# A change to a kernel

A Trainium2 kernel in raw Bass. Each change is traced through the code before it is run; then its result is given, and at the end why.

## The inputs

From the reference program:

~~~python
kernel_name = 'mk_flamingo_gated_d4_seqx_r8_6dfb48'
~~~

The reference program's inputs, by name, type and shape:

~~~text
x: float32 [4, 512, 128]
ctx_1024: float32 [4, 77, 128]
mask_Bx1xSxS2_if1: int32 [4, 1, 512, 77]
mask_BxS2_bk0: bool [4, 77]
g_xattn: float32 [4]
g_ffn: float32 [4]
L0_xattn_qkv_w: float32 [384, 128]
L0_xattn_qkv_b: float32 [384]
L0_xattn_sa_out_w: float32 [128, 128]
L0_xattn_sa_out_b: float32 [128]
L0_xattn_in_proj_w: float32 [384, 128]
L0_xattn_in_proj_b: float32 [384]
L0_xattn_mha_out_w: float32 [128, 128]
L0_xattn_mha_out_b: float32 [128]
L0_xattn_lin1_w: float32 [512, 128]
L0_xattn_lin1_b: float32 [512]
L0_xattn_lin2_w: float32 [128, 512]
L0_xattn_lin2_b: float32 [128]
L0_xattn_ln1_g: float32 [128]
L0_xattn_ln1_b: float32 [128]
L0_xattn_ln2_g: float32 [128]
L0_xattn_ln2_b: float32 [128]
L0_xattn_ln3_g: float32 [128]
L0_xattn_ln3_b: float32 [128]
L0_ffn_gate_w: float32 [16, 128]
L0_ffn_gate_b: float32 [16]
L0_ffn_We1: float32 [16, 128, 64]
L0_ffn_be1: float32 [16, 64]
L0_ffn_We2: float32 [16, 64, 128]
L0_ffn_be2: float32 [16, 128]
L0_ffn_We3: float32 [16, 128, 64]
L0_ffn_be3: float32 [16, 64]
L0_ffn_ws1: float32 [128, 128]
L0_ffn_bs1: float32 [128]
L0_ffn_ws2: float32 [128, 128]
L0_ffn_bs2: float32 [128]
L0_ffn_ws3: float32 [128, 128]
L0_ffn_bs3: float32 [128]
L1_xattn_Wv: float32 [8, 8]
L1_xattn_Wk: float32 [8, 8]
L1_xattn_Wq: float32 [8, 8]
L1_xattn_Wo: float32 [128, 128]
L1_xattn_bo: float32 [128]
L1_ffn_gate_w: float32 [8, 128]
L1_ffn_gate_b: float32 [8]
L1_ffn_W1: float32 [8, 128, 512]
L1_ffn_b1: float32 [8, 512]
L1_ffn_W2: float32 [8, 512, 128]
L1_ffn_b2: float32 [8, 128]
L2_xattn_ln_x_w: float32 [128]
L2_xattn_ln_x_b: float32 [128]
L2_xattn_ln_l_w: float32 [128]
L2_xattn_ln_l_b: float32 [128]
L2_xattn_Wq: float32 [128, 512]
L2_xattn_Wkv: float32 [128, 1024]
L2_xattn_q_scale: float32 [64]
L2_xattn_k_scale: float32 [64]
L2_xattn_Wo: float32 [512, 128]
L2_xattn_ln_o_w: float32 [128]
L2_xattn_ln_o_b: float32 [128]
L2_ffn_gate_w: float32 [8, 128]
L2_ffn_expert_bias: float32 [8]
L2_ffn_w1: float32 [8, 128, 352]
L2_ffn_w2: float32 [8, 352, 128]
L2_ffn_w3: float32 [8, 128, 352]
L3_xattn_Wq1: float32 [128, 128]
L3_xattn_Wk1: float32 [128, 128]
L3_xattn_Wv1: float32 [128, 128]
L3_xattn_Wq2: float32 [128, 128]
L3_xattn_Wk2: float32 [128, 128]
L3_xattn_Wv2: float32 [128, 128]
L3_xattn_fc1_w: float32 [128, 128]
L3_xattn_fc1_b: float32 [128]
L3_xattn_fc2_w: float32 [128, 128]
L3_xattn_fc2_b: float32 [128]
L3_xattn_ln1_g: float32 [128]
L3_xattn_ln1_b: float32 [128]
L3_xattn_ln2_g: float32 [128]
L3_xattn_ln2_b: float32 [128]
L3_xattn_ln3_g: float32 [128]
L3_xattn_ln3_b: float32 [128]
L3_ffn_W_fc: float32 [512, 128]
L3_ffn_b_fc: float32 [512]
L3_ffn_A_fc: float32 [16, 128]
L3_ffn_B_fc: float32 [512, 16]
L3_ffn_W_proj: float32 [128, 512]
L3_ffn_b_proj: float32 [128]
L3_ffn_A_proj: float32 [16, 512]
L3_ffn_B_proj: float32 [128, 16]
~~~

## The kernel

This version passes the check below. Parts that the changes do not touch are left out, as marked.

~~~python
from contextlib import ExitStack
import concourse.bass as bass
from concourse import mybir
F32 = mybir.dt.float32
I32 = mybir.dt.int32
U8 = mybir.dt.uint8
ALU = mybir.AluOpType
ACT = mybir.ActivationFunctionType
AX = mybir.AxisListType
P = 128
B, T, S2 = 4, 512, 77
NT = T // P
J = 2
PASSES = B // J
# ... lines 15 to 22 left out
          + ["l3_q1", "l3_k1", "l3_v1", "l3_q2", "l3_k2", "l3_v2", "l3_f1", "l3_f2"]
          + [f"l3_up{c}" for c in range(4)] + [f"l3_down{c}" for c in range(4)])
COLS = (["l0_bv", "l0_bo", "l0_bq", "l0_bk", "l0_bmv", "l0_bmo"] + [f"l0_bup{c}" for c in range(4)]
        + ["l0_bdown", "ln1_g", "ln1_b", "ln2_g", "ln2_b", "ln3_g", "ln3_b"]
        + [f"be1_{p}" for p in range(8)] + [f"be3_{p}" for p in range(8)] + ["bs1", "bs3", "bs2"]
        + ["l1_bo"] + [f"l1_b1_{e}_{c}" for e in range(8) for c in range(4)] + [f"l1_b2_{e}" for e in range(8)]
        + ["l2_xg", "l2_xb", "l2_lg", "l2_lb", "l2_og", "l2_ob", "l2_qs", "l2_ks"]
        + ["l3_b1", "l3_b2", "l3_n1g", "l3_n1b", "l3_n2g", "l3_n2b", "l3_n3g", "l3_n3b"]
        + [f"l3_bfc{c}" for c in range(4)] + ["l3_bproj"])
CONSTS = {"ident": 128, "upto": 128, "ones": 128, "causal": 128, "heads16": 8, "heads8": 16,
          "halves": 2, "first16": 16, "first8": 8, "first4": 4, "keys": 512}
NORMS = ["l0_in", "l0_1", "l0_2", "l0_3", "l0_moe", "l1_in", "l1_moe", "l2_in", "l2_lat", "l2_out", "l2_moe",
         "l3_in", "l3_1", "l3_2", "l3_3", "l3_ffn"]
def starts(widths):
    out, at = {}, 0
    for name, w in widths.items():
        out[name] = (at, at + w)
        at += w
    return out, at
CONST_AT, CONST_N = starts(CONSTS)
class Order:
    def __init__(self, *names):
        self.names = list(names)
# ... lines 46 to 52 stand in the diff
        def sem(name):
            return ctx.enter_context(nc.semaphore(name))
        psum = ctx.enter_context(nc.psum_tensor("psum", [P, 8, 512], F32))
        def bank(j, k):
            return psum[:, 4 * j + k, :]
        blocks_sb = sb("blocks_sb", [P, len(BLOCKS), P])
        cols_sb = sb("cols_sb", [P, len(COLS)])
        rows_sb = sb("rows_sb", [P, 32])
        consts_sb = sb("consts_sb", [P, CONST_N])
        pair_sel_sb = sb("pair_sel_sb", [16, 8 * P])
        gate16_sb = sb("gate16_sb", [P, 16])
        l1_gate_sb = sb("l1_gate_sb", [P, 8])
        l2_gate_sb = sb("l2_gate_sb", [P, 8])
        be2_sb = sb("be2_sb", [16, P])
        we1_sb = sb("we1_sb", [P, 16, 64])
        we3_sb = sb("we3_sb", [P, 16, 64])
        we2_sb = sb("we2_sb", [P, 8, P])
        HID = w1.shape[2]
        l1w1_sb = sb("l1w1_sb", [P, 8, 512])
        l1w2_sb = sb("l1w2_sb", [P, 8, 4, P])
        l2w1_sb = sb("l2w1_sb", [P, 8, HID])
        l2w3_sb = sb("l2w3_sb", [P, 8, HID])
        l2w2_sb = sb("l2w2_sb", [P, 8, 3, P])
        gates_sb = sb("gates_sb", [P, 8])
        tg_sb = sb("tg_sb", [P, 8])
# ... lines 78 to 83 left out
        def col(name):
            i = COLS.index(name)
            return cols_sb[:, i:i + 1]
        def const(name):
            a, b = CONST_AT[name]
            return consts_sb[:, a:b]
        ident = const("ident")
        def expert_pick(e):
            return ident[0:8, e:e + 1].to_broadcast([8, P])
        def pair_pick(p):
            return pair_sel_sb[:, p * P:(p + 1) * P]
        XT = [sb(f"XT{j}", [P, T]) for j in range(J)]
        FA = [sb(f"FA{j}", [P, T]) for j in range(J)]
        FB = [sb(f"FB{j}", [P, T]) for j in range(J)]
        FC = [sb(f"FC{j}", [P, T]) for j in range(J)]
        XN = [sb(f"XN{j}", [P, NT, P]) for j in range(J)]
        ctxT = [sb(f"ctxT{j}", [P, S2]) for j in range(J)]
        stats = [sb(f"stats{j}", [P, NT, 6]) for j in range(J)]
        mv = [sb(f"mv{j}", [P, NT, 2]) for j in range(J)]
        var = [sb(f"var{j}", [P, NT]) for j in range(J)]
        rstd = [sb(f"rstd{j}", [P, NT]) for j in range(J)]
        arena = sb("arena", [P, 15104])
        used = [0]
        def take(n, rows_=P):
            a = arena[0:rows_, used[0]:used[0] + n]
            used[0] += n
            assert used[0] <= 15104, used[0]
# ... lines 111 to 117 stand in the diff
        inputs = sem("inputs")
        outputs = sem("outputs")
        chain_d = sem("vector_chain")
        chain_a = sem("scalar_chain")
        chain_p = sem("pool_chain")
        pass_done = sem("pass_done")
        cleared = sem("cleared")
        setup_done = sem("setup_done")
        setup_pe = sem("setup_pe")
        setup_act = sem("setup_act")
        setup_pool = sem("setup_pool")
        per_pass = []
        def psem(name):
            per_pass.append(sem(name))
            return per_pass[-1]
        norm_in = psem("norm_in")
        norm_var = psem("norm_var")
        norm_rstd = psem("norm_rstd")
        norm_xn = psem("norm_xn")
        norm_out = psem("norm_out")
        norm_T = psem("norm_T")
        norm = Order(*NORMS)
# ... lines 140 to 160 left out
        def dve_norm(dve, ch, name):
            for j in range(J):
                dve.wait_ge(norm_in, norm(name, j))
                for t in range(NT):
                    ch.tag(nc.vector.bn_stats(stats[j][:, t, :], bank(j, 3)[:, t * P:(t + 1) * P]))
                ch.settle()
                for t in range(NT):
                    ch.tag(nc.vector.bn_aggr(mv[j][:, t, :], stats[j][:, t, :]))
                ch.settle()
                nc.vector.tensor_scalar(var[j][:, :], mv[j][:, :, 1], EPS, None, ALU.add).then_inc(norm_var, 1)
            for j in range(J):
                dve.wait_ge(norm_rstd, norm(name, j))
                for t in range(NT):
                    last = nc.vector.tensor_scalar(XN[j][:, t, :], bank(j, 3)[:, t * P:(t + 1) * P],
                                                   mv[j][:, t, 0:1], rstd[j][:, t:t + 1],
                                                   ALU.subtract, ALU.mult)
                last.then_inc(norm_xn, 1)
        def pool_norm(pool, name):
            for j in range(J):
                pool.wait_ge(norm_var, norm(name, j))
                nc.gpsimd.tensor_tensor(rstd[j][:, :], var[j][:, :], half_sb[:, 0:NT], ALU.pow)\
                    .then_inc(norm_rstd, 1)
        def act_norm(act, name, dst, g=None, b=None):
            for j in range(J):
# ... lines 185 to 187 left out
                else:
                    ins = nc.scalar.activation(dst[j][:, :], bank(j, 2), ACT.Identity, bias=col(b), scale=col(g))
# ... lines 190 to 221 left out
        mask_in = [m.bitcast(I32) for m in blocked]
# ... lines 223 to 234 left out
        def att_pe(pe, layer, Q):
# ... lines 236 to 256 left out
            def outputs_of(g, part):
                j, t, half = units[2 * g]
                pe.wait_ge(att_moved, base + 2 * g + 2)
                for h in range(part * HU // 2, (part + 1) * HU // 2):
# ... lines 261 to 272 left out
            for part in range(2):
                outputs_of(len(units) // 2 - 1, part)
# ... lines 275 to 310 left out
            centre(1)
            for n in range(len(units)):
                u = base + n
                dve.wait_ge(att_exps, u + 1)
                ch.link(nc.vector.tensor_reduce(row_sum[u % 3], by_head(weights[u % 3]), AX.X, ALU.add))
                if n >= 3:
                    dve.wait_ge(att_normed, u - 2)
                nc.vector.reciprocal(row_inv[u % 3], row_sum[u % 3]).then_inc(att_inv, 1)
                if n + 2 < len(units):
                    centre(n + 2)
        def att_pool(pool, layer):
            for u in range(att_base[layer], att_base[layer] + len(att_units[layer])):
                pool.wait_ge(att_inv, u + 1)
                w = by_head(weights[u % 3])
                nc.gpsimd.tensor_tensor(w, w, row_inv[u % 3].unsqueeze(2).to_broadcast([P, HU, S2]), ALU.mult)\
                    .then_inc(att_normed, 1)
        def att_halves(layer):
            return att_base[layer] + len(att_units[layer])
        x_new = psem("x_new")
        x_blk = Order("l0_attn", "l0_moe", "l1_attn", "l1_moe", "l2_attn", "l2_moe", "l3_attn", "l3_ffn")
        l0_prod = psem("l0_prod")
        l0_p = Order("kv", "v", "sa", "q", "mo", "up", "down")
        l0_act = psem("l0_act")
        l0_a = Order("k", "v", "q", "ca", "up", "y")
        l0_dve = psem("l0_dve")
        l0_d = Order("kv", "r1", "r2", "r3")
        used[0] = 0
# ... lines 338 to 344 stand in the diff
                nc.tensor.matmul(bank(j, 1)[0:S2, 0:P], ctxT[j][:, :], blk("l0_mv"), start=True, stop=True)\
                    .then_inc(l0_prod, 1)
            for j in range(J):
                pe_norm_out(pe, "l0_in", j)
            for j in range(J):
                pe.wait_ge(norm_T, norm("l0_in", j))
                nc.tensor.matmul(bank(j, 3), blk("l0_v"), FA[j][:, :], start=True, stop=True).then_inc(l0_prod, 1)
            for j in range(J):
                pe.wait_ge(l0_act, l0_a("v", j))
                nc.tensor.matmul(bank(j, 2), blk("l0_sa"), FB[j][:, :], start=True, stop=True).then_inc(l0_prod, 1)
            for j in range(J):
                pe.wait_ge(l0_dve, l0_d("r1", j))
                pe_norm_in(pe, "l0_1", j, FC[j][:, :])
            for j in range(J):
                pe_norm_out(pe, "l0_1", j)
            for j in range(J):
                pe.wait_ge(norm_T, norm("l0_1", j))
                nc.tensor.matmul(bank(j, 3), blk("l0_q"), FA[j][:, :], start=True, stop=True).then_inc(l0_prod, 1)
            pe.wait_ge(l0_act, l0_a("q", J - 1))
            pe.wait_ge(l0_dve, l0_d("kv", J - 1))
            att_pe(pe, "l0", FB)
            for j in range(J):
                pe.wait_ge(l0_act, l0_a("ca", j))
                nc.tensor.matmul(bank(j, 2), blk("l0_mo"), FC[j][:, :], start=True, stop=True).then_inc(l0_prod, 1)
            for j in range(J):
                pe.wait_ge(l0_dve, l0_d("r2", j))
                pe_norm_in(pe, "l0_2", j, FB[j][:, :])
            for j in range(J):
                pe_norm_out(pe, "l0_2", j)
            for j in range(J):
# ... lines 375 to 377 left out
                last.then_inc(l0_prod, 1)
            for j in range(J):
# ... lines 380 to 383 left out
                last.then_inc(l0_prod, 1)
            for j in range(J):
                pe.wait_ge(l0_dve, l0_d("r3", j))
                pe_norm_in(pe, "l0_3", j, FB[j][:, :])
            for j in range(J):
                pe_norm_out(pe, "l0_3", j)
        def l0_attn_act(act):
            for j in range(J):
                act.wait_ge(l0_prod, l0_p("kv", j))
                nc.scalar.activation(k_feat[j], bank(j, 0)[:, 0:S2], ACT.Identity, bias=col("l0_bk"))\
                    .then_inc(l0_act, 1)
            act_norm(act, "l0_in", FA)
            for j in range(J):
                act.wait_ge(l0_prod, l0_p("v", j))
                nc.scalar.activation(FB[j][:, :], bank(j, 3), ACT.Identity, bias=col("l0_bv")).then_inc(l0_act, 1)
            act_norm(act, "l0_1", FA, "ln1_g", "ln1_b")
            for j in range(J):
                act.wait_ge(l0_prod, l0_p("q", j))
                nc.scalar.activation(FB[j][:, :], bank(j, 3), ACT.Identity, bias=col("l0_bq")).then_inc(l0_act, 1)
            att_act(act, "l0", 0.25)
            for j in range(J):
                act.wait_ge(att_pv, att_halves("l0"))
                nc.scalar.activation(FC[j][:, :], psum[:, 6 + j, :], ACT.Identity, bias=col("l0_bmv")).then_inc(l0_act, 1)
            act_norm(act, "l0_2", FA, "ln2_g", "ln2_b")
            for j in range(J):
                act.wait_ge(l0_prod, l0_p("up", j))
                for c in range(4):
                    last = nc.scalar.activation(hidden[j][:, c * T:(c + 1) * T], bank(j, c), ACT.Relu,
                                                bias=col(f"l0_bup{c}"))
                last.then_inc(l0_act, 1)
            act_norm(act, "l0_3", FA, "ln3_g", "ln3_b")
        def l0_attn_dve(dve, ch):
            for j in range(J):
                dve.wait_ge(l0_act, l0_a("k", j))
                dve.wait_ge(att_zeros, 1)
                ch.tag(nc.vector.tensor_copy(head_blocks(j, 16), bank(j, 1)[0:S2, 0:P].rearrange("p (h d) -> p h d", d=16)))
                nc.vector.tensor_tensor(k_heads[j][:, 0:HU * S2].rearrange("p (h s) -> p h s", s=S2),
                                        k_feat[j].unsqueeze(1).to_broadcast([P, HU, S2]),
                                        const("heads16").unsqueeze(2).to_broadcast([P, HU, S2]), ALU.mult)\
                    .then_inc(l0_dve, 1)
            dve_norm(dve, ch, "l0_in")
            for j in range(J):
                dve.wait_ge(l0_prod, l0_p("sa", j))
                nc.vector.scalar_tensor_tensor(FC[j][:, :], bank(j, 2), col("l0_bo"), FA[j][:, :],
                                               ALU.add, ALU.add).then_inc(l0_dve, 1)
            dve_norm(dve, ch, "l0_1")
            att_dve(dve, ch, "l0")
            for j in range(J):
                dve.wait_ge(l0_prod, l0_p("mo", j))
                nc.vector.scalar_tensor_tensor(FB[j][:, :], bank(j, 2), col("l0_bmo"), FA[j][:, :],
                                               ALU.add, ALU.add).then_inc(l0_dve, 1)
            dve_norm(dve, ch, "l0_2")
            for j in range(J):
                dve.wait_ge(l0_prod, l0_p("down", j))
                nc.vector.scalar_tensor_tensor(FB[j][:, :], bank(j, 0), col("l0_bdown"), FA[j][:, :],
                                               ALU.add, ALU.add).then_inc(l0_dve, 1)
            dve_norm(dve, ch, "l0_3")
            for j in range(J):
                dve.wait_ge(norm_T, norm("l0_3", j))
                nc.vector.scalar_tensor_tensor(XT[j][:, :], FA[j][:, :], tg_sb[:, 0:1], XT[j][:, :],
                                               ALU.mult, ALU.add).then_inc(x_new, 1)
        def l0_attn_pool(pool):
            for j in range(J):
                last = nc.gpsimd.memset(v_heads[j], 0.0)
            last.then_inc(att_zeros, 1)
            pool_norm(pool, "l0_in")
            pool_norm(pool, "l0_1")
            att_pool(pool, "l0")
            pool_norm(pool, "l0_2")
            pool_norm(pool, "l0_3")
        route_e = psem("route_e")
        route_x = psem("route_x")
        route = Order("l0", "l1", "l2")
        logit = [sb(f"logit{j}", [P, NT, 16]) for j in range(J)]
        score = [sb(f"score{j}", [P, NT, 16]) for j in range(J)]
        chosen = [sb(f"chosen{j}", [P, 2, NT, 16]) for j in range(J)]
        combine = [sb(f"combine{j}", [P, NT, 16]) for j in range(J)]
        route_max = [sb(f"route_max{j}", [P, NT]) for j in range(J)]
        def route_exp(act, name):
            for j in range(J):
                act.wait_ge(route_e, route(name, j))
                n = 16 if name == "l0" else 8
                nc.scalar.activation(logit[j][:, :, 0:n], logit[j][:, :, 0:n], ACT.Exp).then_inc(route_x, 1)
        def route_centre(ch, name, j, logits, n, bias=None):
            l, wide = logit[j][:, :, 0:n], [P, NT, n]
            if bias is not None:
                ch.link(nc.vector.tensor_tensor(l, logits, bias.unsqueeze(1).to_broadcast(wide), ALU.add))
                logits = l
            ch.link(nc.vector.tensor_reduce(route_max[j][:, :], logits, AX.X, ALU.max))
            nc.vector.tensor_tensor(l, logits, route_max[j][:, :].unsqueeze(2).to_broadcast(wide), ALU.subtract)\
                .then_inc(route_e, 1)
# ... lines 475 to 505 left out
        l0m_p = Order("gate", "turn", "y")
# ... lines 507 to 514 left out
        def l0_moe_pe(pe):
            for j in range(J):
                pe.wait_ge(x_new, x_blk("l0_attn", j))
                pe_norm_in(pe, "l0_moe", j, XT[j][:, :])
            for j in range(J):
                pe_norm_out(pe, "l0_moe", j)
            pe.wait_ge(loaded_l0_moe, 16 * len(L0_MOE_LOADS))
            for j in range(J):
                pe.wait_ge(norm_T, norm("l0_moe", j))
# ... lines 524 to 551 left out
        def l0_moe_act(act):
            act_norm(act, "l0_moe", FA)
# ... lines 554 to 557 left out
            for u, (p, j) in enumerate(l0m_units):
# ... lines 559 to 561 left out
                nc.scalar.activation(m0_gate[j], bank(j, 0), ACT.Silu,
                                     bias=col(f"be1_{p}" if p < PAIRS else "bs1")).then_inc(l0m_silu, 1)
            for j in range(J):
                act.wait_ge(l0m_back, len(l0m_units) - J + j + 1)
                nc.scalar.activation(FB[j][:, :], bank(j, 3), ACT.Identity, bias=col("bs2")).then_inc(l0m_y, 1)
        def l0_moe_dve(dve, ch):
            dve_norm(dve, ch, "l0_moe")
# ... lines 569 to 595 left out
            for u, (p, j) in enumerate(l0m_units):
# ... lines 597 to 600 left out
                ins = nc.vector.scalar_tensor_tensor(mid, bank(j, 1), col(f"be3_{p}" if p < PAIRS else "bs3"),
# ... lines 602 to 606 left out
            for j in range(J):
                dve.wait_ge(l0m_y, j + 1)
                nc.vector.scalar_tensor_tensor(XT[j][:, :], FB[j][:, :], tg_sb[:, 4:5], XT[j][:, :],
                                               ALU.mult, ALU.add).then_inc(x_new, 1)
        def l0_moe_pool(pool):
            pool_norm(pool, "l0_moe")
        l1_prod = psem("l1_prod")
        l1_p = Order("kv", "q", "o")
        l1_act = psem("l1_act")
        l1_a = Order("k", "q", "ca", "y")
        l1_dve = psem("l1_dve")
        def l1_attn_pe(pe):
            for j in range(J):
                pe.wait_ge(x_new, x_blk("l0_moe", j))
                pe_norm_in(pe, "l1_in", j, XT[j][:, :])
            pe.wait_ge(loaded_later, 16 * len(LATER_LOADS))
            for j in range(J):
                nc.tensor.matmul(bank(j, 0)[:, 0:S2], blk("l1_k"), ctxT[j][:, :], start=True, stop=True)
                nc.tensor.matmul(bank(j, 1)[0:S2, 0:P], ctxT[j][:, :], blk("l1_v"), start=True, stop=True)\
# ... lines 626 to 633 left out
            att_pe(pe, "l1", FB)
            for j in range(J):
                pe.wait_ge(l1_act, l1_a("ca", j))
                nc.tensor.matmul(bank(j, 2), blk("l1_o"), FC[j][:, :], start=True, stop=True).then_inc(l1_prod, 1)
        def l1_attn_act(act):
            for j in range(J):
                act.wait_ge(l1_prod, l1_p("kv", j))
                nc.scalar.activation(k_feat[j], bank(j, 0)[:, 0:S2], ACT.Copy).then_inc(l1_act, 1)
            act_norm(act, "l1_in", FA)
            for j in range(J):
                act.wait_ge(l1_prod, l1_p("q", j))
                nc.scalar.activation(FB[j][:, :], bank(j, 3), ACT.Copy).then_inc(l1_act, 1)
            att_act(act, "l1", 1.0 / float(P) ** 0.5)
            for j in range(J):
                act.wait_ge(att_pv, att_halves("l1"))
                nc.scalar.activation(FC[j][:, :], psum[:, 6 + j, :], ACT.Copy).then_inc(l1_act, 1)
            for j in range(J):
                act.wait_ge(l1_prod, l1_p("o", j))
                nc.scalar.activation(FA[j][:, :], bank(j, 2), ACT.Identity, bias=col("l1_bo")).then_inc(l1_act, 1)
        def l1_attn_dve(dve, ch):
            for j in range(J):
# ... lines 655 to 657 left out
                ch.tag(nc.vector.tensor_scalar(blocked[j], mask_in[j], 0.0, -1e20, ALU.is_equal, ALU.mult))
# ... lines 659 to 662 left out
            dve_norm(dve, ch, "l1_in")
            att_dve(dve, ch, "l1")
            for j in range(J):
                dve.wait_ge(l1_act, l1_a("y", j))
                nc.vector.scalar_tensor_tensor(XT[j][:, :], FA[j][:, :], tg_sb[:, 1:2], XT[j][:, :],
                                               ALU.mult, ALU.add).then_inc(x_new, 1)
        def l1_attn_pool(pool):
            pool.wait_ge(x_new, x_blk("l0_moe", J - 1))
# ... lines 671 to 673 left out
            pool_norm(pool, "l1_in")
# ... lines 675 to 677 left out
        l1m_p = Order("gate", "count", "turn")
        l1m_route = psem("l1m_route")
        l1m_r = Order("chosen", "combine")
# ... lines 681 to 690 left out
        def l1_moe_pe(pe):
            for j in range(J):
                pe.wait_ge(x_new, x_blk("l1_attn", j))
                pe_norm_in(pe, "l1_moe", j, XT[j][:, :])
            for j in range(J):
                pe_norm_out(pe, "l1_moe", j)
            for j in range(J):
                pe.wait_ge(norm_T, norm("l1_moe", j))
# ... lines 699 to 737 left out
        def l1_moe_act(act):
            act_norm(act, "l1_moe", FA)
# ... lines 740 to 743 left out
            for u, (e, j) in enumerate(e8_units):
# ... lines 745 to 748 left out
                for c in range(4):
                    nc.scalar.activation(m1_hid[u % 2][:, c * T:(c + 1) * T], psum[:, c, :], ACT.Relu,
                                         bias=col(f"l1_b1_{e}_{c}"))
                nc.scalar.activation(m1_w[u % 2], psum[:, 4 + u % 2, :], ACT.Copy).then_inc(l1m_act, 1)
        def l1_moe_dve(dve, ch):
            dve_norm(dve, ch, "l1_moe")
# ... lines 755 to 778 left out
            for u, (e, j) in enumerate(e8_units):
# ... lines 780 to 782 left out
                dst = FB[j][:, :] if e == 0 else m1_part[u % 2]
                ins = nc.vector.scalar_tensor_tensor(dst, psum[:, 6 + u % 2, :], col(f"l1_b2_{e}"), m1_w[u % 2],
                                                     ALU.add, ALU.mult)
                if e > 0:
                    ch.link(ins)
                    ins = nc.vector.tensor_tensor(FB[j][:, :], FB[j][:, :], m1_part[u % 2], ALU.add)
                ins.then_inc(l1m_sum, 1)
            for j in range(J):
                dve.wait_ge(l1m_sum, len(e8_units))
                nc.vector.scalar_tensor_tensor(XT[j][:, :], FB[j][:, :], tg_sb[:, 5:6], XT[j][:, :],
                                               ALU.mult, ALU.add).then_inc(x_new, 1)
        def l1_moe_pool(pool):
            pool_norm(pool, "l1_moe")
# ... lines 796 to 856 left out
        def l2_attn_pe(pe):
            for j in range(J):
                pe.wait_ge(x_new, x_blk("l1_moe", j))
                pe_norm_in(pe, "l2_in", j, XT[j][:, :])
            for j in range(J):
                pe_norm_out(pe, "l2_in", j)
            for j in range(J):
                pe.wait_ge(cn_xn, j + 1)
                nc.tensor.transpose(bank(j, 1)[:, 0:S2], ctx_tok[j][:, :], ident[0:S2, 0:S2]).then_inc(cn_out, 1)
# ... lines 866 to 870 left out
            for j in range(J):
# ... lines 872 to 875 left out
                for t in range(NT):
                    nc.tensor.matmul(psum[:, t, :], FB[j][:, t * P:(t + 1) * P], blk4("l2_q0"),
# ... lines 878 to 885 left out
                for c in range(4):
                    if c >= 2:
                        pe.wait_ge(l2_kact, 4 * j + c - 1)
                    nc.tensor.matmul(psum[:, 4 + c % 2, :], blk(f"l2_k{c}"), FB[j][:, :], start=True, stop=True)
# ... lines 890 to 896 left out
                for kc in range(KC):
                    if kc >= 2:
                        pe.wait_ge(l2_vw, KC * j + kc - 1)
                    lhs = FB[j][:, key_cols(kc)] if kc < 4 else kv_ctx[j][:, :]
# ... lines 901 to 942 left out
        def l2_attn_act(act):
            act_norm(act, "l2_in", FA)
            for j in range(J):
                act.wait_ge(cn_out, j + 1)
                nc.scalar.activation(kv_ctx[j][:, :], bank(j, 1)[:, 0:S2], ACT.Identity, bias=col("l2_xb"),
                                     scale=col("l2_xg")).then_inc(cn_T, 1)
            act_norm(act, "l2_lat", FB, "l2_lg", "l2_lb")
# ... lines 950 to 977 left out
            act_norm(act, "l2_out", FB, "l2_og", "l2_ob")
        def l2_attn_dve(dve, ch):
            for j in range(J):
                ch.link(nc.vector.bn_stats(ctx_stats[j][:, :], ctx_tok[j][:, :]))
                ch.link(nc.vector.bn_aggr(ctx_mv[j][:, :], ctx_stats[j][:, :]))
                ch.tag(nc.vector.tensor_scalar(shift_ctx[j][:, :], key_ok[j][:, :], 0.0, LOW, ALU.is_equal, ALU.mult))
# ... lines 984 to 986 left out
            for j in range(J):
                dve.wait_ge(cn_rstd, j + 1)
                nc.vector.tensor_scalar(ctx_tok[j][:, :], ctx_tok[j][:, :], ctx_mv[j][:, 0:1], ctx_rstd[j][:, :],
                                        ALU.subtract, ALU.mult).then_inc(cn_xn, 1)
            dve_norm(dve, ch, "l2_in")
            dve_norm(dve, ch, "l2_lat")
# ... lines 993 to 1034 left out
            dve_norm(dve, ch, "l2_out")
            for j in range(J):
                dve.wait_ge(norm_T, norm("l2_out", j))
                nc.vector.scalar_tensor_tensor(XT[j][:, :], FB[j][:, :], tg_sb[:, 2:3], XT[j][:, :],
                                               ALU.mult, ALU.add).then_inc(x_new, 1)
        def l2_attn_pool(pool):
# ... lines 1041 to 1044 left out
            pool_norm(pool, "l2_in")
            pool.wait_ge(x_new, x_blk("l1_moe", J - 1))
            ones = v_wide.rearrange("p k (h two) n -> p (k h) (two n)", two=2)[:, :, HD:HD + P]
            nc.gpsimd.memset(ones, 1.0).then_inc(l2_ones, 1)
            pool_norm(pool, "l2_lat")
            half = half_sb[:, 0:8]
            for j in range(J):
# ... lines 1052 to 1057 left out
                nc.gpsimd.tensor_tensor(k_inv[0:S2, 4, :], k_len[0:S2, 4, :], half[0:S2], ALU.pow)\
                    .then_inc(chain_p, 1)
                nc.gpsimd.tensor_tensor(k_inv[:, 0:4, :], k_len[:, 0:4, :], half.unsqueeze(1).to_broadcast([P, 4, 8]),
                                        ALU.pow).then_inc(l2_kinv, 1)
            pool_norm(pool, "l2_out")
        HC = 3
        l2m_prod = psem("l2m_prod")
        l2m_p = Order("gate", "turn")
# ... lines 1066 to 1079 left out
        def l2_moe_pe(pe):
            for j in range(J):
                pe.wait_ge(x_new, x_blk("l2_attn", j))
                pe_norm_in(pe, "l2_moe", j, XT[j][:, :])
            for j in range(J):
                pe_norm_out(pe, "l2_moe", j)
            for j in range(J):
                pe.wait_ge(norm_T, norm("l2_moe", j))
# ... lines 1088 to 1128 left out
        def l2_moe_act(act):
            act_norm(act, "l2_moe", FA)
# ... lines 1131 to 1140 left out
        def l2_moe_dve(dve, ch):
            dve_norm(dve, ch, "l2_moe")
# ... lines 1143 to 1172 left out
            for j in range(J):
                dve.wait_ge(l2m_back, units * HC)
                nc.vector.scalar_tensor_tensor(XT[j][:, :], psum[:, 6 + j, :], tg_sb[:, 6:7], XT[j][:, :],
                                               ALU.mult, ALU.add).then_inc(x_new, 1)
        def l2_moe_pool(pool):
            pool_norm(pool, "l2_moe")
        INV_SQRT8 = 1.0 / 8.0 ** 0.5
        l3_prod = psem("l3_prod")
        l3_p = Order("qkv", "row", "qk2", "s2", "turn2", "z2", "f1", "f2")
        l3_act = psem("l3_act")
        l3_a = Order("qk", "qk2", "exp2", "turn2", "f1")
        l3_dve = psem("l3_dve")
        l3_d = Order("v", "pad", "r1", "v2", "e2", "w2", "r2", "r3")
# ... lines 1186 to 1206 left out
        def l3_attn_pe(pe):
            for j in range(J):
                pe.wait_ge(x_new, x_blk("l2_moe", j))
                pe_norm_in(pe, "l3_in", j, XT[j][:, :])
# ... lines 1211 to 1220 left out
            for j in range(J):
                pe.wait_ge(l3_act, l3_a("qk", j))
                nc.tensor.matmul(bank(j, 2), FB[j][:, 0:1].to_broadcast([P, P]), FC[j][:, :],
                                 start=True, stop=True).then_inc(l3_prod, 1)
            def scores(u):
# ... lines 1226 to 1229 left out
                nc.tensor.matmul(psum[:, u % 2, 0:k], FB[j][:, t * P:k], FC[j][:, 0:k], start=True, stop=True)\
# ... lines 1231 to 1254 left out
            for j in range(J):
                pe.wait_ge(l3_dve, l3_d("r1", j))
                if j == 0:
                    pe.wait_ge(s3_move, len(s3_units))
                pe_norm_in(pe, "l3_1", j, FB[j][:, :])
            for j in range(J):
                pe_norm_out(pe, "l3_1", j)
            for j in range(J):
                pe.wait_ge(norm_T, norm("l3_1", j))
                nc.tensor.matmul(bank(j, 0), blk("l3_q2"), FA[j][:, :], start=True, stop=True)
                nc.tensor.matmul(bank(j, 1)[:, 0:S2], blk("l3_k2"), ctxT[j][:, :], start=True, stop=True)
                nc.tensor.matmul(bank(j, 1)[0:S2, P:2 * P], ctxT[j][:, :], blk("l3_v2"), start=True, stop=True)\
                    .then_inc(l3_prod, 1)
            for j in range(J):
                pe.wait_ge(l3_act, l3_a("qk2", j))
                nc.tensor.matmul(bank(j, 2)[:, 0:S2], FB[j][:, 0:1].to_broadcast([P, P]), k2[j],
                                 start=True, stop=True)
                for t in range(NT):
                    last = nc.tensor.matmul(bank(j, 3)[:, t * S2:(t + 1) * S2], FB[j][:, t * P:(t + 1) * P], k2[j],
# ... lines 1274 to 1283 left out
            for j in range(J):
                pe.wait_ge(l3_dve, l3_d("r2", j))
                pe_norm_in(pe, "l3_2", j, FB[j][:, :])
# ... lines 1287 to 1291 left out
            for j in range(J):
                pe.wait_ge(l3_act, l3_a("f1", j))
                nc.tensor.matmul(bank(j, 1), blk("l3_f2"), FC[j][:, :], start=True, stop=True).then_inc(l3_prod, 1)
            for j in range(J):
                pe.wait_ge(l3_dve, l3_d("r3", j))
                pe_norm_in(pe, "l3_3", j, FB[j][:, :])
            for j in range(J):
                pe_norm_out(pe, "l3_3", j)
        def l3_attn_act(act):
            act_norm(act, "l3_in", FA)
            for j in range(J):
                act.wait_ge(l3_prod, l3_p("qkv", j))
                nc.scalar.activation(FB[j][:, :], bank(j, 0), ACT.Copy)
                nc.scalar.activation(FC[j][:, :], bank(j, 1), ACT.Copy).then_inc(l3_act, 1)
# ... lines 1306 to 1314 left out
            for j in range(J):
                act.wait_ge(l3_prod, l3_p("qk2", j))
                nc.scalar.activation(FB[j][:, :], bank(j, 0), ACT.Copy)
# ... lines 1318 to 1325 left out
            for j in range(J):
                act.wait_ge(l3_prod, l3_p("f1", j))
                nc.scalar.activation(FC[j][:, :], bank(j, 0), ACT.Relu, bias=col("l3_b1")).then_inc(l3_act, 1)
# ... lines 1329 to 1336 left out
        def l3_attn_dve(dve, ch):
# ... lines 1338 to 1341 left out
            dve_norm(dve, ch, "l3_in")
# ... lines 1343 to 1369 left out
            for j in range(J):
                dve.wait_ge(s3_z, NT * (j + 1))
                nc.vector.tensor_tensor(FB[j][:, :], psum[:, 4 + j, :], FA[j][:, :], ALU.add).then_inc(l3_dve, 1)
            dve_norm(dve, ch, "l3_1")
# ... lines 1374 to 1391 left out
            for j in range(J):
                dve.wait_ge(l3_prod, l3_p("z2", j))
                nc.vector.tensor_tensor(FB[j][:, :], bank(j, 1), FA[j][:, :], ALU.add).then_inc(l3_dve, 1)
            dve_norm(dve, ch, "l3_2")
            for j in range(J):
                dve.wait_ge(l3_prod, l3_p("f2", j))
                nc.vector.scalar_tensor_tensor(FB[j][:, :], bank(j, 1), col("l3_b2"), FA[j][:, :],
                                               ALU.add, ALU.add).then_inc(l3_dve, 1)
            dve_norm(dve, ch, "l3_3")
            for j in range(J):
                dve.wait_ge(norm_T, norm("l3_3", j))
                nc.vector.scalar_tensor_tensor(XT[j][:, :], FA[j][:, :], tg_sb[:, 3:4], XT[j][:, :],
                                               ALU.mult, ALU.add).then_inc(x_new, 1)
        def l3_attn_pool(pool):
            for name in ("l3_in", "l3_1", "l3_2", "l3_3"):
                pool_norm(pool, name)
        l3f_prod = psem("l3f_prod")
        l3f_p = Order("up", "down")
        l3f_act = psem("l3f_act")
        l3f_a = Order("up", "y")
        used[0] = 0
        hidden3 = [take(4 * T) for _ in range(J)]
        def l3_ffn_pe(pe):
            for j in range(J):
                pe.wait_ge(x_new, x_blk("l3_attn", j))
                pe_norm_in(pe, "l3_ffn", j, XT[j][:, :])
            for j in range(J):
                pe_norm_out(pe, "l3_ffn", j)
            for j in range(J):
                pe.wait_ge(norm_T, norm("l3_ffn", j))
                for c in range(4):
                    last = nc.tensor.matmul(bank(j, c), blk(f"l3_up{c}"), FA[j][:, :], start=True, stop=True)
                last.then_inc(l3f_prod, 1)
            for j in range(J):
                pe.wait_ge(l3f_act, l3f_a("up", j))
                for c in range(4):
                    last = nc.tensor.matmul(bank(j, 0), blk(f"l3_down{c}"), hidden3[j][:, c * T:(c + 1) * T],
                                            start=(c == 0), stop=(c == 3))
                last.then_inc(l3f_prod, 1)
        def l3_ffn_act(act):
            act_norm(act, "l3_ffn", FA)
            for j in range(J):
                act.wait_ge(l3f_prod, l3f_p("up", j))
                for c in range(4):
                    last = nc.scalar.activation(hidden3[j][:, c * T:(c + 1) * T], bank(j, c), ACT.Gelu,
                                                bias=col(f"l3_bfc{c}"))
                last.then_inc(l3f_act, 1)
            for j in range(J):
                act.wait_ge(l3f_prod, l3f_p("down", j))
                nc.scalar.activation(FB[j][:, :], bank(j, 0), ACT.Identity, bias=col("l3_bproj")).then_inc(l3f_act, 1)
        def l3_ffn_dve(dve, ch):
# ... lines 1443 to 1449 stand in the diff
        quant_most = sem("quant_most")
        quant_all = sem("quant_all")
        quant_lora = sem("quant_lora")
        quant = sb("quant", [P, 2, 4])
        ROUND = 1.5 * 2.0 ** 23
        def quant_w(n):
            return blk4(("l3_up0", "l3_down0")[n])
        def quant_pe(pe):
            nc.tensor.matmul(psum[:, 0, :], lora_sb[:, 0, 0:P], lora_sb[:, 1, 0:512], start=True, stop=True)
            for c in range(4):
                last = nc.tensor.matmul(psum[:, 1, c * P:(c + 1) * P], lora_sb[:, 0, P + c * P:2 * P + c * P],
                                        lora_sb[:, 1, 512:512 + P], start=True, stop=True)
            last.then_inc(quant_lora, 1)
        def quant_pool(pool):
            pool.wait_ge(quant_most, 2)
            for n in range(2):
                nc.gpsimd.partition_all_reduce(quant[:, n, 1:2], quant[:, n, 0:1], P, bass.bass_isa.ReduceOp.max)\
                    .then_inc(quant_all, 1)
        def quant_most_dve():
            for n in range(2):
                nc.vector.tensor_reduce(quant[:, n, 0:1], quant_w(n), AX.X, ALU.max, apply_absolute_value=True)\
                    .then_inc(quant_most, 1)
# ... lines 1472 to 1487 left out
            on_both(lambda n: nc.vector.tensor_tensor(r[n], r[n], w[n], ALU.subtract))
            on_both(lambda n: nc.vector.tensor_tensor(w[n], w[n], r[n], ALU.add))
            dve.wait_ge(quant_lora, 1)
            on_both(lambda n: nc.vector.scalar_tensor_tensor(w[n], psum[:, n, :], 2.0, w[n], ALU.mult, ALU.add))
        INPUT_DMAS = 5 * J
        L0_LAST, L3_FIRST = BLOCKS.index("l1_q"), BLOCKS.index("l3_up0")
        FIRST_LOADS = [
            (gates_sb[:, :], gates), (cols_sb[:, :], cols), (rows_sb[:, :], rows), (consts_sb[:, :], consts),
            (blocks_sb[:, L3_FIRST:, :], blocks[:, L3_FIRST:, :]),
            (lora_sb[:, 0, 0:P], A_fc), (lora_sb[:, 1, 0:512], B_fc),
            (lora_sb[:, 0, P:P + 512], A_proj), (lora_sb[:, 1, 512:512 + P], B_proj),
            (blocks_sb[:, 0:L0_LAST, :], blocks[:, 0:L0_LAST, :])]
        L0_MOE_LOADS = [
            (pair_sel_sb[:, :], pair_sel), (gate16_sb[:, :], gate16), (be2_sb[:, :], be2),
            (we1_sb[:, :, :], We1.rearrange("e d i -> d e i")), (we3_sb[:, :, :], We3.rearrange("e d i -> d e i")),
            (we2_sb[:, :, :], We2.rearrange("(p two) i d -> (two i) p d", two=2))]
        LATER_LOADS = [
            (blocks_sb[:, L0_LAST:L3_FIRST, :], blocks[:, L0_LAST:L3_FIRST, :]),
            (l1_gate_sb[:, :], l1_gate), (l2_gate_sb[:, :], l2_gate),
            (l1w1_sb[:, :, :], W1.rearrange("e d f -> d e f"))] + [
            (l1w2_sb[:, e:e + 4, :, :], W2[e:e + 4].rearrange("e (c p) d -> p e c d", p=P)) for e in (0, 4)] + [
            (l2w1_sb[:, :, :], w1.rearrange("e d f -> d e f")), (l2w3_sb[:, :, :], w3.rearrange("e d f -> d e f"))] + [
# ... lines 1510 to 1518 stand in the diff
        POOL_PARTS = [l0_attn_pool, l0_moe_pool, l1_attn_pool, l1_moe_pool, l2_attn_pool, l2_moe_pool, l3_attn_pool, l3_ffn_pool]
        block = ctx.enter_context(nc.Block())
        def pass_end(eng, i):
            eng.sem_inc(pass_done, 1)
            eng.wait_ge(cleared, i + 1)
        @block.sync
        def _(sp):
            def load(dst, src):
# ... lines 1527 to 1550 stand in the diff
            ch = Chain(pool, setup_pool)
            ch.tag(nc.gpsimd.memset(half_sb[:, :], -0.5))
            ch.tag(nc.gpsimd.memset(carry_sb[:, :], 0.0))
            pool.wait_ge(setup_done, 1)
            ch.tag(nc.gpsimd.partition_all_reduce(qk_most[:, :], qk_scale[:, :], P, bass.bass_isa.ReduceOp.absmax))
# ... lines 1556 to 1562 stand in the diff
        def _(pe):
            pe.wait_ge(loaded, 16 * len(FIRST_LOADS))
# ... lines 1565 to 1571 stand in the diff
        def _(act):
            act.wait_ge(loaded, 16 * len(FIRST_LOADS))
            nc.scalar.activation(tg_sb[:, :], gates_sb[:, :], ACT.Tanh).then_inc(setup_act, 1)
            for dst, src in L0_MOE_LOADS:
                nc.scalar.dma_start(dst, src).then_inc(loaded_l0_moe, 16)
# ... lines 1577 to 1583 stand in the diff
        def _(dve):
            ch = Chain(dve, chain_d)
            dve.wait_ge(loaded, 16 * len(FIRST_LOADS))
            quant_most_dve()
            nc.vector.tensor_tensor(qk_scale[:, :], col("l2_qs"), col("l2_ks"), ALU.mult).then_inc(setup_done, 1)
            dve.wait_ge(setup_pool, 3)
            nc.vector.tensor_scalar(shift[:, :], qk_most[:, :], -8.0, None, ALU.mult).then_inc(setup_done, 1)
            dve.wait_ge(setup_done, 2)
            qc = Chain(dve, quant_step)
            quant_dve(dve, qc)
# ... lines 1594 to 1600 stand in the diff
    return [a[:, i * P:(i + 1) * P] for i in range(a.shape[1] // P)]
def _stack_blocks(np, i):
    def per_head(w):
        a = np.zeros((P, P), w.dtype)
        for h in range(16):
            a[8 * h:8 * h + 8, 8 * h:8 * h + 8] = w.T
        return a
    qkv, inp = i["L0_xattn_qkv_w"], i["L0_xattn_in_proj_w"]
    out = [qkv[256:384].T, i["L0_xattn_sa_out_w"].T, inp[0:128].T, inp[128:256].T, inp[256:384].T,
           i["L0_xattn_mha_out_w"].T]
    out += _square(i["L0_xattn_lin1_w"].T)
    out += [i["L0_xattn_lin2_w"].T[c * P:(c + 1) * P] for c in range(4)]
    out += [i["L0_ffn_ws1"], i["L0_ffn_ws3"], i["L0_ffn_ws2"]]
    out += [per_head(i["L1_xattn_Wq"]), per_head(i["L1_xattn_Wk"]), per_head(i["L1_xattn_Wv"]), i["L1_xattn_Wo"].T]
    out += _square(i["L2_xattn_Wq"]) + _square(i["L2_xattn_Wkv"])
    out += [i["L2_xattn_Wo"][c * P:(c + 1) * P] for c in range(4)]
    out += [i[f"L3_xattn_{n}"] for n in ("Wq1", "Wk1", "Wv1", "Wq2", "Wk2", "Wv2", "fc1_w", "fc2_w")]
    out += _square(i["L3_ffn_W_fc"].T)
    out += [i["L3_ffn_W_proj"].T[c * P:(c + 1) * P] for c in range(4)]
    assert len(out) == len(BLOCKS)
    return np.ascontiguousarray(np.stack(out, axis=1))
def _stack_cols(np, i):
    qkv_b, in_b = i["L0_xattn_qkv_b"], i["L0_xattn_in_proj_b"]
# ... lines 1624 to 1648 left out
def kernel(**inputs):
# ... lines 1650 to 1652 left out
    i = {k: np.asarray(v) for k, v in inputs.items()}
    consts, pair_sel = _constants(np)
    laid = {
        "x": i["x"].transpose(0, 2, 1),
        "ctx_t": i["ctx_1024"].transpose(0, 2, 1), "ctx_k": i["ctx_1024"],
        "attn_mask": i["mask_Bx1xSxS2_if1"], "key_mask": i["mask_BxS2_bk0"],
# ... lines 1659 to 1666 left out
        "A_fc": i["L3_ffn_A_fc"], "B_fc": i["L3_ffn_B_fc"].T, "A_proj": i["L3_ffn_A_proj"],
        "B_proj": i["L3_ffn_B_proj"].T,
# ... lines 1669 to 1679 left out
~~~

## The check

Each version is built for the chip and then run in the instruction-level simulator with its race detector on. The run must end, and the outputs must be finite and agree with the reference within bounds. A version can fail by a data race, a semaphore race, a deadlock, NaN or inf, wrong values, a read of memory that it has not written, or a refusal by the build. The simulator fills memory that was never written with NaN and refuses most reads of bytes that still belong to an earlier tile.

## Change 1, to the kernel above

~~~diff
--- before.py
+++ after.py
@@ -46,7 +46,7 @@
     def __call__(self, name, j):
         return self.names.index(name) * J + j + 1
 def flamingo_kernel(nc, x, ctx_t, ctx_k, attn_mask, key_mask, gates, blocks, cols, rows, consts, pair_sel, gate16, be2, l1_gate, l2_gate, We1, We2, We3, W1, W2, w1, w2, w3,
-                    A_fc, B_fc, A_proj, B_proj, out, stop=99):
+                    A_fc, B_fc, A_proj, B_proj, out):
     with ExitStack() as ctx:
         def sb(name, shape, dt=F32):
             return ctx.enter_context(nc.sbuf_tensor(name, shape, dt))
@@ -111,7 +111,6 @@
             return a
         ctx_tok = [sb(f"ctx_tok{j}", [S2, P]) for j in range(J)]
         key_ok = [sb(f"key_ok{j}", [S2, 1], U8) for j in range(J)]
-        step = sem("step")
         loaded = sem("loaded")
         loaded_l0_moe = sem("loaded_l0_moe")
         loaded_later = sem("loaded_later")
@@ -338,7 +337,6 @@
         hidden = [take(4 * T) for _ in range(J)]
         def l0_attn_pe(pe):
             for j in range(J):
-                pe.wait_ge(inputs, INPUT_DMAS * 16)
                 pe_norm_in(pe, "l0_in", j, XT[j][:, :])
             for j in range(J):
                 nc.tensor.matmul(bank(j, 0)[:, 0:S2], blk("l0_k"), ctxT[j][:, :], start=True, stop=True)
@@ -1443,7 +1441,7 @@
             dve_norm(dve, ch, "l3_ffn")
             for j in range(J):
                 dve.wait_ge(l3f_act, l3f_a("y", j))
-                nc.vector.scalar_tensor_tensor(XT[j][:, :], FB[j][:, :], tg_sb[:, 7:8], XT[j][:, :],
+                nc.vector.scalar_tensor_tensor(FC[j][:, :], FB[j][:, :], tg_sb[:, 7:8], XT[j][:, :],
                                                ALU.mult, ALU.add).then_inc(x_new, 1)
         def l3_ffn_pool(pool):
             pool_norm(pool, "l3_ffn")
@@ -1510,9 +1508,6 @@
             (l2w2_sb[0:hid_rows(c), :, c, :], w2[:, c * P:c * P + hid_rows(c), :].rearrange("e p d -> p e d"))
             for c in range(3)]
         ENGINES = 4
-        DONE = ["l0_attn", "l0_moe", "l1_attn", "l1_moe", "l2_attn", "l2_moe", "l3_attn", "l3_ffn"][min(stop, 8) - 1]
-        def LAST_X(j):
-            return x_blk(DONE, j)
         PE_PARTS = [l0_attn_pe, l0_moe_pe, l1_attn_pe, l1_moe_pe, l2_attn_pe, l2_moe_pe, l3_attn_pe, l3_ffn_pe]
         ACT_PARTS = [l0_attn_act, l0_moe_act, l1_attn_act, l1_moe_act, l2_attn_act, l2_moe_act, l3_attn_act, l3_ffn_act]
         DVE_PARTS = [l0_attn_dve, l0_moe_dve, l1_attn_dve, l1_moe_dve, l2_attn_dve, l2_moe_dve, l3_attn_dve, l3_ffn_dve]
@@ -1527,24 +1522,34 @@
                 sp.dma_start(dst, src).then_inc(loaded, 16)
             for dst, src in FIRST_LOADS:
                 load(dst, src)
-            with sp.Fori(0, PASSES) as i:
+            def load_ctx(b, j):
+                sp.dma_start(ctxT[j][:, :], ctx_t[bass.ds(b, 1)].rearrange("o f t -> (o f) t")).then_inc(inputs, 16)
+                sp.dma_start(ctx_tok[j][:, :], ctx_k[bass.ds(b, 1)].rearrange("o s f -> (o s) f")).then_inc(inputs, 16)
+                sp.dma_start(key_ok[j][:, :], key_mask[bass.ds(b, 1)].rearrange("o s -> s o")).then_inc(inputs, 16)
+                sp.dma_start(mask_in[j].rearrange("p (t s) -> p t s", s=S2),
+                             attn_mask[bass.ds(b, 1)].rearrange("a o (t p) s -> p (a o t) s", p=P)).then_inc(inputs, 16)
+            def load_x(b, j):
+                sp.dma_start(XT[j][:, :], x[bass.ds(b, 1)].rearrange("o f t -> (o f) t")).then_inc(inputs, 16)
+            def store(b, j):
+                sp.wait_ge(x_new, x_blk("l3_ffn", j))
+                sp.dma_start(out[bass.ds(b, 1)].rearrange("o f t -> (o f) t"), FC[j][:, :]).then_inc(outputs, 16)
+            for j in range(J):
+                load_x(j, j)
+                load_ctx(j, j)
+            with sp.Fori(0, PASSES - 1) as i:
+                sp.wait_ge(x_new, x_blk("l3_attn", J - 1))
                 for j in range(J):
-                    b = i * J + j
-                    sp.dma_start(XT[j][:, :], x[bass.ds(b, 1)].rearrange("o f t -> (o f) t")).then_inc(inputs, 16)
-                    sp.dma_start(ctxT[j][:, :], ctx_t[bass.ds(b, 1)].rearrange("o f t -> (o f) t")).then_inc(inputs, 16)
-                    sp.dma_start(ctx_tok[j][:, :], ctx_k[bass.ds(b, 1)].rearrange("o s f -> (o s) f")).then_inc(inputs, 16)
-                    sp.dma_start(key_ok[j][:, :], key_mask[bass.ds(b, 1)].rearrange("o s -> s o")).then_inc(inputs, 16)
-                    sp.dma_start(mask_in[j].rearrange("p (t s) -> p t s", s=S2),
-                                 attn_mask[bass.ds(b, 1)].rearrange("a o (t p) s -> p (a o t) s", p=P)).then_inc(inputs, 16)
+                    load_ctx((i + 1) * J + j, j)
                 for j in range(J):
-                    sp.wait_ge(x_new, LAST_X(j))
-                    sp.dma_start(out[bass.ds(i * J + j, 1)].rearrange("o f t -> (o f) t"), XT[j][:, :]).then_inc(outputs, 16)
-                sp.wait_ge(outputs, 16 * J)
+                    store(i * J + j, j)
+                    load_x((i + 1) * J + j, j)
                 sp.wait_ge(pass_done, ENGINES * (i + 1))
-                sp.sem_inc(step, 1)
-                for s in per_pass + [inputs, outputs, chain_d, chain_a, chain_p]:
+                for s in per_pass + [chain_d, chain_a, chain_p]:
                     sp.sem_clear(s)
                 sp.sem_inc(cleared, 1)
+            for j in range(J):
+                store((PASSES - 1) * J + j, j)
+            sp.wait_ge(outputs, 16 * J * PASSES)
         quant_step = sem("quant_step")
         @block.gpsimd
         def _(pool):
@@ -1556,7 +1561,7 @@
             pool.wait_ge(setup_pool, ch.n)
             quant_pool(pool)
             with pool.Fori(0, PASSES) as i:
-                for part in POOL_PARTS[:stop]:
+                for part in POOL_PARTS:
                     part(pool)
                 pass_end(pool, i)
         @block.tensor
@@ -1565,7 +1570,8 @@
             quant_pe(pe)
             pe.wait_ge(setup_done, 3)
             with pe.Fori(0, PASSES) as i:
-                for part in PE_PARTS[:stop]:
+                pe.wait_ge(inputs, 16 * INPUT_DMAS * (i + 1))
+                for part in PE_PARTS:
                     part(pe)
                 pass_end(pe, i)
         @block.scalar
@@ -1577,7 +1583,7 @@
             for dst, src in LATER_LOADS:
                 nc.scalar.dma_start(dst, src).then_inc(loaded_later, 16)
             with act.Fori(0, PASSES) as i:
-                for part in ACT_PARTS[:stop]:
+                for part in ACT_PARTS:
                     part(act)
                 pass_end(act, i)
         @block.vector
@@ -1594,7 +1600,7 @@
             dve.sem_inc(setup_done, 1)
             dve.wait_ge(setup_act, 1)
             with dve.Fori(0, PASSES) as i:
-                for part in DVE_PARTS[:stop]:
+                for part in DVE_PARTS:
                     part(dve, ch)
                 pass_end(dve, i)
 def _square(a):
~~~

### Trace

1. The diff, hunk by hunk.
 - Signature: `stop=99` is dropped.
 - `step = sem("step")` is removed.
 - `l0_attn_pe`: `pe.wait_ge(inputs, INPUT_DMAS * 16)` is removed.
 - `l3_ffn_dve`: the last result goes to `FC[j]` instead of `XT[j]`; `XT[j]` is still read.
 - `DONE` and `LAST_X` are removed.
 - Sync block: inputs of the first pass are loaded before the loop. The loop runs `PASSES - 1` trips and loads the next pass's inputs. Stores read `FC[j]`. The in-loop wait on `outputs` is gone, `inputs` and `outputs` leave the clear list, and the last stores follow the loop.
 - Pool, tensor, scalar and vector loops: `[:stop]` is dropped. The tensor loop gains `pe.wait_ge(inputs, 16 * INPUT_DMAS * (i + 1))`.

2. Names. `stop`, `DONE`, `LAST_X` and `step` have no remaining use in the printed lines. A default of 99 made each slice the full list of eight parts, and `min(99, 8) - 1 = 7` selected `l3_ffn`. `store` now names `x_blk("l3_ffn", j)`, so the waited value is the same: 7*2 + j + 1, that is 15 and 16.

3. Inputs count. `INPUT_DMAS = 5 * J = 10`. Before the loop, each j issues one `load_x` and four DMAs in `load_ctx`, so 10 DMAs give 160. PE at i=0 waits for 160. Trip 0 of the sync loop issues four context loads per j and one `load_x` per j, again 10, for a total of 320. PE at i=1 waits for 320. Could a second-round increment meet the first wait? The second round starts after `x_new` reaches `x_blk("l3_attn", 1)` = 6*2+1+1 = 14, and that needs PE past its first wait. Both values count complete groups, and `inputs` is no longer cleared, so the arithmetic closes.

4. Prefetch of the context buffers. Does `load_ctx` overwrite bytes still being read? `ctxT` is last read on printed lines by the `l3_k2` and `l3_v2` matmuls, whose results lead through `l3_prod` to the `l3_2`..`l3_3` chain and then to `x_new` = 14. `ctx_tok` and `key_ok` are read in the layer 2 parts, which precede it. `mask_in` is a bitcast of `blocked`, whose allocation is in lines left out; whether it shares arena columns with `hidden3` cannot be decided here.

5. Prefetch of `XT[j]`. `load_x` follows `sp.wait_ge(x_new, x_blk("l3_ffn", j))`. The DVE instruction that increments to 15+j is itself the last reader of `XT[j]`; the PE read in `pe_norm_in(pe, "l3_ffn", ...)` lies earlier on the chain. The new load is therefore behind both reads. The new destination `FC[j]` is an F32 SBUF tensor `[P, T]`, legal for VectorE, and `l3_ffn` has no other use of FC on printed lines.

6. Store against the next pass's write of `FC[j]`. Pass 0's store reads FC[j]; pass 1 writes FC[j] in `l0_attn_dve` (`FC[j][:, :], bank(j, 2), col("l0_bo")`). What orders them? The in-loop `sp.wait_ge(outputs, 16 * J)` was removed, and `outputs` is next waited on only after the loop. An indirect link exists: `load_x` of the same j is issued after the store on the same sync queue, and PE waits for all 320. The Trainium skill (DMA: Bandwidth & Descriptors) says that issuing order is not completion order, but that within one queue of one SDMA engine a later descriptor's completion means an earlier one has finished reading. Both transfers have 128 partitions, so both use 16 engines. On the chip this covers a read of FC; whether the race detector credits it is not shown. A race here stays possible, not certain.

7. The clear. In trip 0, `sp.wait_ge(pass_done, ENGINES * (i + 1))` waits for 4, one increment per engine. Each engine then sits in `eng.wait_ge(cleared, i + 1)` = 1. The sync engine clears `per_pass` and the three chains, after its own waits on `x_new`, then increments `cleared` to 1. The clears are between the engines' last use and their release, so this part is ordered.

8. The handshake over all trips. `B = 4`, `J = 2`, so `PASSES = 2`.
 - The sync loop `sp.Fori(0, PASSES - 1)` runs one trip, i=0. Its one `sp.sem_inc(cleared, 1)` leaves `cleared` at 1.
 - Pool, tensor, scalar and vector loops still run `Fori(0, PASSES)`, two trips, and each ends in `pass_end(eng, i)`.
 - At i=0: `pass_done` +1 each, wait `cleared >= 1`, met.
 - At i=1: `pass_done` goes 4 to 8, then `eng.wait_ge(cleared, 2)`.

 Who brings `cleared` to 2? After its loop the sync block only runs `store((PASSES - 1) * J + j, j)` for two j, giving x_new waits of 15 and 16, and `sp.wait_ge(outputs, 16 * J * PASSES)` = 64. Four stores at 16 give 64, so sync itself ends. No statement after the loop increments `cleared`, and the printed `pass_end` is unaltered and has no exception for the last pass. In the old text the sync loop ran two trips and gave 2; the shortened loop took one increment away without the matching wait. All four engines wait for 2 with the value at 1.

9. Does anything avoid that wait? The trip count of `Fori(0, 2)` is fixed by the old code: sync's loop with the same bounds covered batches 0 to 3 through `i * J + j`, so i takes 0 and 1. `cleared` is not in the clear list, and no other printed line touches it. The outputs have been stored by then, but the instruction streams of Pool, PE, ACT and DVE never end.

10. Weighing. The wait for `cleared >= 2` at the end of the second pass is unsatisfied on every schedule. The FC store overlap of step 6 would be met earlier, in pass 1, but it is possible only if the detector ignores the queue's read order. `mask_in` placement is undecided. The forecast is a hang after the last pass, with all four compute engines stuck in `pass_end`.

Verdict before the run: it deadlocks (chance of passing: 3 in 100).

### Result

The version deadlocked.

~~~text
DeadlockException: Deadlock detected!
simulate(): machine quiescent with 5 timeline(s) still parked — deadlock:
  The program has branches, so an instruction said to be still to come may never run.
  Core 0: ACT is stuck at I-3493 (RegisterAlu, just after kernel.py:1439): cleared (Sem109) is 1 and must be >= 2. Everything found on this core that adds to it has run; SP I-183 (ISA, kernel.py:1548) is the last in program order.
  Core 0: PL is stuck at I-345 (RegisterAlu, just after kernel.py:180): cleared (Sem109) is 1 and must be >= 2. Everything found on this core that adds to it has run; SP I-183 (ISA, kernel.py:1548) is the last in program order.
  Core 0: DVE is stuck at I-5415 (RegisterAlu, just after kernel.py:1444): cleared (Sem109) is 1 and must be >= 2. Everything found on this core that adds to it has run; SP I-183 (ISA, kernel.py:1548) is the last in program order.
  Core 0: PE is stuck at I-2509 (RegisterAlu, just after kernel.py:1426): cleared (Sem109) is 1 and must be >= 2. Everything found on this core that adds to it has run; SP I-183 (ISA, kernel.py:1548) is the last in program order.
  Core 0: SP is stuck at I-5429 (EventSemaphore, just after kernel.py:1535): barrier_Pool_Activation_PE_DVE_SP_release (Sem97) is 0 and must be >= 1. PL I-5432 (EventSemaphore) would add 4, but comes 5 instructions after I-345, where PL is stuck.
~~~

## Trying a fix

Step 8 found this fault: the message's ACT, PL, DVE and PE lines each show `cleared` at 1 against 2. SP waits only at the block's closing barrier, on Sem97 at 0, behind PL. The repair has to supply SP's second increment, after its last stores.

~~~diff
--- before.py
+++ after.py
@@ -1551,4 +1551,5 @@
                 store((PASSES - 1) * J + j, j)
             sp.wait_ge(outputs, 16 * J * PASSES)
+            sp.sem_inc(cleared, 1)
         quant_step = sem("quant_step")
         @block.gpsimd
~~~

The wait on `outputs` needs only `x_new` at 15 and 16, both raised before `pass_end`, so no cycle arises. The second increment follows the first in SP's program order, hence after the increment counted by the earlier waits. The remaining risk is the `FC[j]` store against pass 1's write: `load_x` follows each store on SP's queue and PE waits for 320, but the detector must credit that read order. This weighs towards a pass. Chance of passing: 88 in 100.

The patched version passed the check.

The run confirms that the missing increment was the only fault the check finds here. The patch cures it with one line and adds no wait, so the prefetch and the overlap of the stores with the next pass stay. That no race was reported on `FC[j]` fits the queue's read order but does not prove it, and the patched version was not run on a chip. The try says that the increment has to come after the last stores, which is stricter than needed: directly after SP's loop it would also follow the first increment and bring `cleared` to 2. Leaving out the wait in `pass_end` after the last pass would be another repair. Neither was run.

## Why change 1 failed

The rule comes from the code: the increments of `cleared` have to add up to every value that an engine waits for. In the earlier passing kernel the sync loop made as many trips as the compute loops, each with one `sp.sem_inc(cleared, 1)`; that satisfied the second wait in `pass_end`. Peeling the last trip kept its stores and dropped its increment.

A chip would hang too (not run): the wait cannot be satisfied, and the Trainium skill (Debugging Trainium Hangs) lists unsatisfiable semaphore waits as a cause of hangs.

The trace in hindsight. Step 8 decided it, and step 9 excluded another increment. Step 8 has one false phrase, "so sync itself ends": the store count of 64 is right, but SP then parks at the closing barrier, so five timelines are stuck, not four.

Step 6 left the overlap on `FC[j]` open. The patched version keeps it: no wait on `outputs` stands between the store of pass 0 and the write of pass 1. The order rests on `load_x` behind each store and on PE's wait for 320. Within one ring a later packet's write comes after an earlier packet's read, so this holds where both transfers of a `j` split over the same engines in the same way. The check passed it.

Step 4 left `mask_in` undecided, but the printed lines help. `hidden` and `hidden3` both take their space directly after `used[0] = 0`, with the same sizes. The earlier kernel loaded `mask_in` before layer 0 wrote `hidden`, read it in layer 1 and passed, so `mask_in` does not share those columns.

To carry over. When a change lowers the trip count of one engine's loop, recount each semaphore that its body increments, with the increments of any peeled copy, against every wait on that semaphore.
